# A change to a kernel

A Trainium2 kernel in Tile for eight cores. Each change is traced through the code before it is run; then its result is given, and at the end why.

## The inputs

From the reference program:

~~~python
kernel_name = 'mk_cond_seq_d2_seqx_r4_797be2'
~~~

The reference program's inputs, by name, type and shape, before any split over the cores:

~~~text
x: bfloat16 [8, 256, 256]
cond_256: bfloat16 [8, 64]
fside_BxS_0: bfloat16 [8, 256]
L0_cond_Wd: bfloat16 [128, 256]
L0_cond_bd: bfloat16 [128]
L0_cond_Wu: bfloat16 [256, 128]
L0_cond_bu: bfloat16 [256]
L0_cond_Wdd: bfloat16 [32768, 64]
L0_cond_bdd: bfloat16 [32768]
L0_cond_Wdu: bfloat16 [32768, 64]
L0_cond_bdu: bfloat16 [32768]
L1_cond_W_t1: bfloat16 [256, 64]
L1_cond_b_t1: bfloat16 [256]
L1_cond_W_t2: bfloat16 [256, 256]
L1_cond_b_t2: bfloat16 [256]
L1_cond_W_c: bfloat16 [1536, 256]
L1_cond_b_c: bfloat16 [1536]
L1_cond_W_qkv: bfloat16 [768, 256]
L1_cond_b_qkv: bfloat16 [768]
L1_cond_W_o: bfloat16 [256, 256]
L1_cond_b_o: bfloat16 [256]
L1_cond_W_f1: bfloat16 [1024, 256]
L1_cond_b_f1: bfloat16 [1024]
L1_cond_W_f2: bfloat16 [256, 1024]
L1_cond_b_f2: bfloat16 [256]
~~~

## The kernel

This version passes the check below.

~~~python
from contextlib import ExitStack
import concourse.bass as bass
import concourse.tile as tile
from concourse import mybir
from concourse.libnrt import (
    CoreAddress,
    get_dma_mask_from_physical,
    logical_to_physical_core_id,
)
from concourse.masks import make_identity
BF = mybir.dt.bfloat16
F32 = mybir.dt.float32
ACT = mybir.ActivationFunctionType
ALU = mybir.AluOpType
AX = mybir.AxisListType
ALL8 = ("core_a", "core_b", "hbm")
def input_shard_spec():
    return {
        "x": (ALL8, None, None),
        "fside_BxS_0": (ALL8, None),
        "L0_cond_Wdd": (ALL8, None),
        "L0_cond_Wdu": (ALL8, None),
        "L1_cond_W_c": (ALL8, None),
        "L1_cond_W_f1": (ALL8, None),
        "L1_cond_W_f2": (None, ALL8),
    }
def kernel(tc, ins, outs):
    with tc.sbuf_pool(name="sb", bufs=1) as sb, tc.psum_pool(name="ps", bufs=1) as ps, ExitStack() as stack:
        _body(tc, ins, outs, sb, ps, stack)
def _body(tc, ins, outs, sb, ps, stack):
    nc = tc.nc
    out = outs[0]
    W = {k.split("cond_", 1)[1]: v for k, v in ins.items() if k.startswith("L")}
    x, cond, fside = ins["x"], ins["cond_256"], ins["fside_BxS_0"]
    def T(shape, name, dtype=BF):
        return sb.tile(shape, dtype, name=name)
    def bank(tag, bufs, name, dtype):
        return ps.tile([128, 512 if dtype == F32 else 1024], dtype, name=name, tag=tag, bufs=bufs)
    def gen(name, dtype=F32):
        return bank("g", 7, name, dtype)
    st = sb_ = gen
    recv = T([64, 1024], "recv")
    gout = T([128, 2, 7, 256], "gout")
    rw = T([128, 8, 512], "rw")
    rc = T([128, 8, 384], "rc")
    cc = stack.enter_context(
        tc.collective(replica_groups=[list(range(8))], shared_outs=[recv[:], gout[:], rw[:], rc[:]], sems=5))
    stack.enter_context(tc.manual_schedule(engines={mybir.EngineType.PE, mybir.EngineType.DVE,
                                                    mybir.EngineType.Activation, mybir.EngineType.SP,
                                                    mybir.EngineType.Pool}))
    pid = nc.gpsimd.partition_id()
    vec, act, pe, pool, sync = nc.vector, nc.scalar, nc.tensor, nc.gpsimd, nc.sync
    act.preload_act_table_set("natural_log_exp_and_others")
    cdup = T([8, 2, 64], "cdup")
    hw = T([128, 2, 32, 64], "hw")
    BA = T([128, 128], "BA")
    BT = T([128, 128], "BT")
    VB = T([128, 256], "VB")
    zer = T([128, 512], "zer")
    hblk = T([128, 32], "hblk")
    ident = T([128, 128], "ident")
    ident01 = T([128, 128], "ident01")
    ones = T([128, 128], "ones")
    wqT = T([128, 2, 2, 4, 128], "wqT")
    mpad = T([128, 2, 4, 128], "mpad")
    vaug = T([128, 2, 16, 17], "vaug")
    epst = T([128, 1], "epst", F32)
    cblk = T([128, 2], "cblk")
    make_identity(nc, ident[:])
    vec.memset(zer[:], 0.0)
    vec.memset(BA[:], 0.0)
    vec.memset(hblk[:], 0.0)
    vec.memset(BT[:], 0.0)
    vec.memset(BT[0:4, :].rearrange("p (g e) -> p g e", e=32)[:, :, 16:17], 1.0)
    vec.memset(VB[:], 0.0)
    vec.memset(ones[:], 1.0)
    vec.memset(epst[:], 1e-5)
    vec.memset(cblk[:], 0.0)
    vec.memset(wqT[:], 0.0)
    vec.memset(mpad[:], 0.0)
    vec.memset(vaug[:], 1.0)
    def rows(v, n):
        return v.flatten().rearrange("(r c) -> r c", r=n)
    def nat(name, src, c):
        t = T([128, c, src.shape[1]], name)
        return t, dict(out=t[:], in_=src[:, :].rearrange("(c p) h -> p c h", p=128))
    wsrc = [W["Wdd"][:, :].rearrange("(p s) h -> p s h", s=32),
            W["Wdu"][:, :].rearrange("(p s) h -> p s h", s=32)]
    for sh in range(2):
        for m in range(2):
            eng = sync if m == 0 else act
            eng.dma_start(out=hw[:, m, sh * 16:sh * 16 + 16, :], in_=wsrc[m][:, sh * 16:sh * 16 + 16, :])
    sync.dma_start(out=cdup[:], in_=cond[:, :].unsqueeze(1).to_broadcast([8, 2, 64]))
    wt1, d = nat("wt1", W["W_t1"], 2)
    sync.dma_start(**d)
    wt2, d = nat("wt2", W["W_t2"], 2)
    sync.dma_start(**d)
    xn = T([128, 2, 256], "xn")
    act.dma_start(out=xn[:], in_=x[0].rearrange("(c p) d -> p c d", p=128))
    wcs = T([96, 2, 256], "wcs")
    sync.dma_start(out=wcs[:], in_=W["W_c"][:, :].rearrange("(p t) h -> p t h", t=2))
    pool.dma_start(out=BA[32:33, :].rearrange("p (k h) -> p k h", k=2),
                   in_=cond[bass.ds(pid, 1), :].unsqueeze(1).to_broadcast([1, 2, 64]))
    RB = {}
    r0 = 0
    for nm, src, n in [("b_t1", W["b_t1"][:], 2), ("b_t2", W["b_t2"][:], 2), ("fs", fside[:, :], 2),
                       ("b_c", W["b_c"][:], 12), ("bd", W["bd"][:], 1)]:
        RB[nm] = r0
        pool.dma_start(out=BA[r0:r0 + n, :], in_=rows(src, n))
        r0 += n
    for k, nm in enumerate(("b_o", "b_f2")):
        pool.dma_start(out=BT[72 + 2 * k:74 + 2 * k, :], in_=rows(W[nm][:], 2))
    pool.dma_start(out=BT[64:72, :], in_=rows(W["b_f1"][:], 8))
    wqkv = T([128, 6, 256], "wqkv")
    wqkv_src = W["W_qkv"][:, :].rearrange("(c p) h -> p c h", p=128)
    sync.dma_start(out=wqkv[:, 0:4, :], in_=wqkv_src[:, 0:4, :])
    wbase = T([64, 1024], "wbase")
    bbase = T([64, 1024], "bbase")
    def base_dma(dst, a, b):
        for m, nm in enumerate([a, b]):
            src = W[nm][:, :].flatten() if nm[0] == "W" else W[nm][:]
            sync.dma_start(out=dst[m:64:2, :], in_=src.rearrange("(q f) -> q f", f=1024))
    base_dma(wbase, "Wd", "Wu")
    base_dma(bbase, "bdd", "bdu")
    sync.dma_start(out=VB[0:1, :], in_=rows(W["bu"][:], 1))
    resid = ps.tile([128, 2, 256], F32, name="resid", tag="resid", bufs=1)
    def warm(dst, n):
        for _ in range(n):
            pe.matmul(dst, lhsT=zer[:, 0:128], rhs=zer[:, 0:dst.shape[-1]], start=True, stop=True,
                      skip_group_check=True)
    warm(resid[:].rearrange("p a b -> p (a b)"), 7)
    WT = T([128, 32, 128], "WT")
    hsb = T([128, 32, 32], "hsb")
    def hwt(s0, n, eng, alloc):
        p = alloc(f"phw{s0}", BF)
        for i in range(n):
            for m in range(2):
                pe.transpose(p[64 * m:64 * m + 64, i * 128:(i + 1) * 128], hw[:, m, s0 + i, :], ident[:],
                             tile_position=(0, 64 * m))
        eng(out=WT[:, s0:s0 + n, :].rearrange("p s c -> p (s c)"), in_=p[:, 0:n * 128])
    def hyper(sh):
        p = sb_(f"phs{sh}")
        for j in range(4):
            rhs = WT[:, sh * 16:sh * 16 + 16, j * 32:j * 32 + 32].rearrange("k s c -> k c s")
            pe.matmul(p[32 * j:32 * j + 32, :], lhsT=hblk[:], rhs=rhs, start=True, stop=True,
                      tile_position=(0, 32 * j))
        return act.activation(out=hsb[:, :, sh * 16:sh * 16 + 16], in_=p[:].rearrange("p (c s) -> p c s", s=16),
                              func=ACT.Copy, scale=0.1)
    hwt(0, 8, vec.tensor_copy, st)
    hwt(8, 4, vec.tensor_copy, st)
    hwt(12, 4, act.copy, st)
    pcb = gen("pcb", BF)
    pe.transpose(pcb[:, 0:8], cdup[:].rearrange("b k h -> b (k h)"), ident[0:8, 0:8])
    vec.tensor_copy(out=hblk[0:64, 0:32:4], in_=pcb[0:64, 0:8])
    vec.tensor_copy(out=hblk[64:128, 2:32:4], in_=pcb[64:128, 0:8])
    vec.tensor_scalar(out=ident01[:], in0=ident[:], scalar1=0.1, scalar2=None, op0=ALU.mult)
    hwt(16, 4, vec.tensor_copy, st)
    hwt(20, 4, act.copy, st)
    hwt(24, 4, vec.tensor_copy, st)
    hwt(28, 2, act.copy, st)
    hwt(30, 2, vec.tensor_copy, st)
    hyper(0)
    pxt = st("pxt", BF)
    for dc in range(2):
        for lt in range(2):
            pe.transpose(pxt[:, dc * 256 + lt * 128: dc * 256 + lt * 128 + 128],
                         xn[:, lt, dc * 128:(dc + 1) * 128], ident[:])
    for h in range(2):
        p = gen(f"phs1{h}")
        for j in range(4):
            rhs = WT[:, 16:32, j * 32 + 16 * h:j * 32 + 16 * h + 16].rearrange("k s c -> k c s")
            pe.matmul(p[32 * j:32 * j + 32, 0:256], lhsT=hblk[:], rhs=rhs, start=True, stop=True,
                      tile_position=(0, 32 * j))
        o_, i_ = hsb[:, 16 * h:16 * h + 16, 16:32], p[:, 0:256].rearrange("p (c s) -> p c s", s=16)
        if h == 0:
            vec.tensor_scalar(out=o_, in0=i_, scalar1=0.1, scalar2=None, op0=ALU.mult)
        else:
            last_h = act.activation(out=o_, in_=i_, func=ACT.Copy, scale=0.1)
    pwcs = st("pwcs", BF)
    for kc in range(2):
        for t in range(2):
            pe.transpose(pwcs[:, kc * 192 + t * 96:kc * 192 + t * 96 + 96], wcs[:, t, kc * 128:(kc + 1) * 128],
                         ident[0:96, 0:96])
    fwc = T([128, 384], "fwc")
    act.copy(out=fwc[:].rearrange("p (k c t) -> p k t c", k=2, t=2),
             in_=pwcs[:, 0:384].rearrange("p (k t c) -> p k t c", k=2, t=2))
    pbt = gen("pbt", BF)
    pe.transpose(pbt[:, 0:128], wt1[:].rearrange("p c h -> p (c h)"), ident[:])
    pba = gen("pba", BF)
    pe.transpose(pba[:, 0:128], BA[:], ident[:])
    pt2 = st("pt2", BF)
    for kc in range(2):
        for oc in range(2):
            c = (kc * 2 + oc) * 128
            pe.transpose(pt2[:, c:c + 128], wt2[:, oc, kc * 128:(kc + 1) * 128], ident[:])
    wt1T = T([128, 128], "wt1T")
    vec.tensor_copy(out=wt1T[:], in_=pbt[:, 0:128])
    inc = cc.remote_dma_broadcast_einops(
        recv[:], hsb[:].rearrange("p c s -> p (c s)")[0:128:2, :],
        remote_sem=cc.sems[0], rearrange="R (j S m) f -> S (R j m) f", sizes={"j": 4, "m": 2})
    cc.wait_inc(cc.sems[0], inc, acquire=[recv[:]])
    inc = cc.remote_dma_broadcast_einops(rc[:], fwc[:], remote_sem=cc.sems[4], repeat="R p f -> S p R f")
    cc.wait_inc(cc.sems[4], inc, acquire=[rc[:]])
    wf1, d = nat("wf1", W["W_f1"], 1)
    gated = sync.dma_start(**d)
    tc.add_manual_dep(gated.ins, last_h.ins.name,
                      mybir.DependencyInfo(mybir.DependencyClass.Sync, mybir.DependencyReason.DATA),
                      reason="weights behind the exchange")
    wf2, d = nat("wf2", W["W_f2"], 2)
    sync.dma_start(**d)
    sync.dma_start(out=BT[0:4, :].rearrange("s (g e) -> s g e", e=32)[:, :, 0:16],
                   in_=W["b_qkv"][0:256].rearrange("(s g d) -> s g d", s=4, d=16))
    sync.dma_start(out=BT[76:78, :], in_=rows(W["b_qkv"][512:768], 2))
    sync.dma_start(out=wqkv[:, 4:6, :], in_=wqkv_src[:, 4:6, :])
    wo, d = nat("wo", W["W_o"], 2)
    sync.dma_start(**d)
    bcol = T([128, 32], "bcol", F32)
    def bc(nm, n):
        return bcol[:, RB[nm]:RB[nm] + n]
    vec.tensor_copy(out=cblk[0:64, 0:1], in_=pba[0:64, 32:33])
    vec.tensor_copy(out=cblk[64:128, 1:2], in_=pba[64:128, 32:33])
    vec.tensor_copy(out=bcol[:], in_=pba[:, 0:32])
    wt2T = T([128, 2, 256], "wt2T")
    act.copy(out=wt2T[:].rearrange("p a b -> p (a b)"), in_=pt2[:, 0:512])
    pz = gen("pz")
    pe.matmul(pz[:, 0:2], lhsT=wt1T[:], rhs=cblk[:], start=True, stop=True)
    z = T([128, 2], "z", F32)
    u = T([128, 2], "u")
    vec.tensor_tensor(out=z[:], in0=pz[:, 0:2], in1=bc("b_t1", 2), op=ALU.add)
    def silu2(zt, ut, nm):
        th = T([128, 2], "th" + nm, F32)
        act.activation(out=th[:], in_=zt[:], func=ACT.Exp, scale=-1.0)
        vec.tensor_scalar(out=th[:], in0=th[:], scalar1=1.0, scalar2=None, op0=ALU.add)
        vec.reciprocal(out=th[:], in_=th[:])
        vec.tensor_tensor(out=ut[:], in0=th[:], in1=zt[:], op=ALU.mult)
    bfs = T([128, 2], "bfs", F32)
    vec.tensor_tensor(out=bfs[:], in0=bc("b_t2", 2), in1=bc("fs", 2), op=ALU.add)
    silu2(z, u, "1")
    xT = T([128, 2, 256], "xT")
    act.copy(out=xT[:].rearrange("p a b -> p (a b)"), in_=pxt[:, 0:512])
    ccol = T([128, 12], "ccol", F32)
    wvT = T([128, 2, 256], "wvT")
    pqw = {}
    def wqkvt(kc):
        pq = st(f"pq{kc}", BF)
        for c in range(4):
            pe.transpose(pq[:, c * 128:(c + 1) * 128], wqkv[:, c, kc * 128:(kc + 1) * 128], ident[:])
        pqw[kc] = pq
    def wqe(kc, i):
        act.copy(out=wqT[:, i, kc, :, :].rearrange("p s (g e) -> p (s g) e", e=32)[:, :, 0:16],
                 in_=pqw[kc][:, i * 256:(i + 1) * 256].rearrange("p (g d) -> p g d", d=16))
    def wvt():
        for kc in range(2):
            for c in range(2):
                o = 512 + (kc * 2 + c) * 128
                pe.transpose(pbb[:, o:o + 128], wqkv[:, 4 + c, kc * 128:(kc + 1) * 128], ident[:])
    pe.matmul(resid[:].rearrange("p a b -> p (a b)"), lhsT=ident[:], rhs=xn[:].rearrange("p a b -> p (a b)"),
              start=True, stop=False, skip_group_check=True)
    pl0 = [gen("pl00"), gen("pl01")]
    def l0w(src, idt, first, last):
        for c in range(8):
            n, h = divmod(c, 2)
            pe.matmul(pl0[h][:, n * 64:(n + 1) * 64], lhsT=src[:, c * 128:(c + 1) * 128], rhs=idt[0:64, 0:64],
                      start=(first and n == 0), stop=(last and n == 3), skip_group_check=True)
    l0w(wbase, ident, True, False)
    l0w(bbase, ident01, False, False)
    l0w(recv, ident, False, True)
    wdT = T([128, 2, 32, 4], "wdT")
    wuT = T([128, 32, 8], "wuT")
    def wdu(h, m, cp):
        v = pl0[h][:, 0:256].rearrange("p (n q m) -> p q n m", n=4, q=32)[:, :, :, m]
        cp(out=wdT[:, h, :, :] if m == 0 else wuT[:].rearrange("p q (n h) -> p h q n", h=2)[:, h, :, :], in_=v)
    wdu(0, 0, vec.tensor_copy)
    wdu(1, 0, act.copy)
    wdu(0, 1, vec.tensor_copy)
    wdu(1, 1, act.copy)
    pt = gen("pt")
    for oc in range(2):
        for kc in range(2):
            pe.matmul(pt[:, oc:oc + 1], lhsT=wt2T[:, kc, oc * 128:(oc + 1) * 128], rhs=u[:, kc:kc + 1],
                      start=(kc == 0), stop=(kc == 1))
    z2 = T([128, 2], "z2", F32)
    u2 = T([128, 2], "u2")
    vec.tensor_tensor(out=z2[:], in0=pt[:, 0:2], in1=bfs[:], op=ALU.add)
    th2 = T([128, 2], "th2", F32)
    act.activation(out=th2[:], in_=z2[:], func=ACT.Exp, scale=-1.0)
    vec.tensor_scalar(out=th2[:], in0=th2[:], scalar1=1.0, scalar2=None, op0=ALU.add)
    pd = [gen("pd0"), gen("pd1")]
    wqkvt(0)
    dT = T([128, 256], "dT")
    for lt in range(2):
        for dh in range(2):
            pe.matmul(pd[lt][:, 0:128], lhsT=wdT[:, dh, :, :].rearrange("p q n -> p (q n)"),
                      rhs=xT[:, dh, lt * 128:(lt + 1) * 128], start=(dh == 0), stop=(dh == 1))
    act.activation(out=dT[:, 0:128], in_=pd[0][:, 0:128], func=ACT.Relu, bias=bc("bd", 1))
    wqe(0, 0)
    for lt in range(2):
        pe.matmul(resid[:, lt, :], lhsT=ones[:], rhs=VB[:], start=False, stop=False, skip_group_check=True)
    wqkvt(1)
    warm(gen("wm1")[:], 1)
    vec.tensor_scalar(out=dT[:, 128:256], in0=pd[1][:, 0:128], scalar1=bc("bd", 1), scalar2=0.0, op0=ALU.add,
                      op1=ALU.max)
    vec.reciprocal(out=th2[:], in_=th2[:])
    vec.tensor_tensor(out=u2[:], in0=th2[:], in1=z2[:], op=ALU.mult)
    for lt in range(2):
        pe.matmul(resid[:, lt, :], lhsT=dT[:, lt * 128:(lt + 1) * 128], rhs=wuT[:].rearrange("p q c -> p (q c)"),
                  start=False, stop=False, skip_group_check=True)
    abias = T([128, 4], "abias", F32)
    diag = T([128, 8, 128], "diag")
    def mkdiag(eng, i):
        v = abias[:, i:i + 1] if i < 4 else ccol[:, 4 + i:5 + i]
        eng.tensor_scalar(out=diag[:, i, :], in0=ident[:], scalar1=v, scalar2=None, op0=ALU.mult)
    class LN:
        def __init__(self, nm, gc, bcl, per_lt=False):
            self.per_lt = per_lt
            self.nm, self.gc, self.bcl = nm, gc, bcl
            self.pT = []
            self.src = [resid[:, 0, :], resid[:, 1, :]]
            self.hT = T([128, 2, 256], "hT" + nm)
            self.hn = T([128, 2, 256], "hn" + nm)
            self.dg = T([128, 2, 128], "dg" + nm)
            self.st = T([128, 2, 6], "st" + nm, F32)
            self.mv = T([128, 2, 2], "mv" + nm, F32)
            self.rs = T([128, 2], "rs" + nm, F32)
        def stats(self, lt):
            vec.bn_stats(out=self.st[:, lt, :], in_=self.src[lt])
        def aggr(self, lt):
            vec.bn_aggr(out=self.mv[:, lt, :], in_=self.st[:, lt, :])
        def rstd(self, lt):
            r = self.rs[:, lt:lt + 1]
            act.activation(out=r, in_=self.mv[:, lt, 1:2], func=ACT.Ln, bias=epst[:])
            act.activation(out=r, in_=r, func=ACT.Exp, scale=-0.5)
        def center(self, lt):
            vec.tensor_scalar(out=self.hn[:, lt, :], in0=self.src[lt], scalar1=self.mv[:, lt, 0:1], scalar2=None,
                              op0=ALU.subtract)
        def scale(self, lt):
            vec.tensor_scalar(out=self.dg[:, lt, :], in0=ident[:], scalar1=self.rs[:, lt:lt + 1], scalar2=None,
                              op0=ALU.mult)
        def trans(self, lt):
            self.pT += [gen(f"pT{self.nm}{lt}{d}") for d in range(1 if self.per_lt else 2)]
            for d in range(2):
                pe.matmul(self.slot(lt, d), lhsT=self.hn[:, lt, d * 128:(d + 1) * 128], rhs=self.dg[:, lt, :],
                          start=True, stop=True, skip_group_check=True)
        def slot(self, lt, d):
            b, o = (lt, d) if self.per_lt else (2 * lt + d, 0)
            return self.pT[b][:, o * 128:(o + 1) * 128]
        def head(self):
            self.stats(0)
            self.aggr(0)
            self.rstd(0)
            self.stats(1)
            self.center(0)
            if self.per_lt:
                self.scale(0)
            self.aggr(1)
            self.rstd(1)
            if not self.per_lt:
                self.scale(0)
            self.center(1)
        def evac(self, lt, engs, ds=(0, 1)):
            for d in ds:
                g = ccol[:, self.gc + d:self.gc + d + 1]
                b = ccol[:, self.bcl + d:self.bcl + d + 1]
                o_, i_ = self.hT[:, d, lt * 128:(lt + 1) * 128], self.slot(lt, d)
                if engs[d] is act:
                    act.activation(out=o_, in_=i_, func=ACT.Identity, scale=g, bias=b)
                else:
                    vec.tensor_scalar(out=o_, in0=i_, scalar1=g, scalar2=b, op0=ALU.mult, op1=ALU.add)
    rcf = rc[:].rearrange("p r f -> p (r f)")
    pc = gen("pc")
    warm(pc[:], 1)
    for c in range(12):
        for kc in range(2):
            o = [(u_ // 3) * 384 + kc * 192 + (u_ % 3) * 64 for u_ in (2 * c, 2 * c + 1)]
            for m in range(1 if o[1] - o[0] == 64 else 2):
                sl = slice(0, 128) if o[1] - o[0] == 64 else slice(64 * m, 64 * m + 64)
                pe.matmul(pc[sl, c:c + 1], lhsT=rcf[:, o[m]:o[m] + sl.stop - sl.start], rhs=u2[:, kc:kc + 1],
                          start=(kc == 0), stop=(kc == 1), tile_position=(0, 64 * m) if sl.stop - sl.start == 64 else None)
    ln1 = LN("a", 0, 2)
    wqe(0, 1)
    wqe(1, 0)
    wqe(1, 1)
    warm(gen("wm0")[:], 1)
    ln1.head()
    vec.tensor_tensor(out=ccol[:], in0=pc[:, 0:12], in1=bc("b_c", 12), op=ALU.add)
    ln1.trans(0)
    wf2T = T([128, 8, 256], "wf2T")
    woT = T([128, 2, 256], "woT")
    def wot(p):
        for kc in range(2):
            for oc in range(2):
                c = (kc * 2 + oc) * 128
                pe.matmul(p[:, c:c + 128], lhsT=wo[:, oc, kc * 128:(kc + 1) * 128], rhs=diag[:, 4 + oc, :],
                          start=True, stop=True)
        vec.tensor_copy(out=woT[:].rearrange("p a b -> p (a b)"), in_=p[:])
    pfw = st("pfw", BF)
    for kc in range(2):
        pe.transpose(pfw[:, kc * 128:(kc + 1) * 128], wf1[:, 0, kc * 128:(kc + 1) * 128], ident[:])
    for oc in range(2):
        pe.transpose(pfw[:, 256 + oc * 128:384 + oc * 128], wf2[:, oc, :], ident[:])
    pbb = gen("pbb", BF)
    pe.transpose(pbb[:, 0:128], BT[:], ident[:])
    for i in (6, 7):
        mkdiag(pool, i)
    p0 = [gen("pqk00"), gen("pqk01")]
    wvt()
    bbf = T([128, 6], "bbf", F32)
    bqk = T([128, 4], "bqk", F32)
    bvc = bbf[:, 4:6]
    ln1.scale(1)
    ln1.evac(0, (act, vec))
    ln1.trans(1)
    vec.tensor_copy(out=bqk[:], in_=pbb[:, 0:4])
    vec.tensor_copy(out=bbf[:], in_=pbb[:, 72:78])
    ln1.evac(1, (act, vec))
    act.copy(out=wvT[:].rearrange("p a b -> p (a b)"), in_=pbb[:, 512:1024])
    x1s = T([128, 256], "x1s", F32)
    vec.tensor_copy(out=x1s[:], in_=resid[:, 1, :])
    pool.tensor_tensor(out=abias[:], in0=ccol[:, 8:12], in1=bbf[:, 0:4], op=ALU.mult)
    for i in (4, 5, 0, 1, 2, 3):
        mkdiag(pool, i)
    hT = ln1.hT
    qk = T([128, 4, 2, 256], "qk")
    qA = T([128, 4, 256], "qA")
    osb = T([128, 2, 256], "osb")
    E = {}
    pqk = {}
    def proj(s, parts=(0, 1)):
        b = bqk[:, s:s + 1]
        def one(p, i, a=0, b=256):
            for kc in range(2):
                pe.matmul(p[:, i * 256 + a:i * 256 + b], lhsT=wqT[:, i, kc, s, :], rhs=hT[:, kc, a:b],
                          start=(kc == 0), stop=(kc == 1))
        if s == 0:
            for lt in range(2):
                for i in range(2):
                    one(p0[i], i, lt * 128, lt * 128 + 128)
                if lt == 0:
                    warm(pa2[:, 256:512], 1)
            for i in range(2):
                o_, i_ = qk[:, s, i, :], p0[i][:, i * 256:(i + 1) * 256]
                if i == 0:
                    act.activation(out=o_, in_=i_, func=ACT.Identity, bias=b)
                else:
                    vec.tensor_scalar(out=o_, in0=i_, scalar1=b, scalar2=None, op0=ALU.add)
        else:
            if 0 in parts:
                pqk[s] = gen(f"pqk{s}")
            for i in parts:
                one(pqk[s], i)
    def qke(s, eng=None):
        if eng is vec:
            vec.tensor_scalar(out=qk[:, s, :, :].rearrange("p a b -> p (a b)"), in0=pqk[s][:],
                              scalar1=bqk[:, s:s + 1], scalar2=None, op0=ALU.add)
            return
        act.activation(out=qk[:, s, :, :].rearrange("p a b -> p (a b)"), in_=pqk[s][:], func=ACT.Identity,
                       bias=bqk[:, s:s + 1])
    def smax(s, g, n=0):
        p = sb_(f"pS{s}{g}")
        if n:
            warm(p[:], n)
        for qt in range(2):
            pe.matmul(p[:, qt * 256:(qt + 1) * 256], lhsT=qk[32 * g:32 * g + 32, s, 0, qt * 128:(qt + 1) * 128],
                      rhs=qk[32 * g:32 * g + 32, s, 1, :], start=True, stop=True, tile_position=(32 * g, 0))
        vec.tensor_reduce(out=mpad[:, :, s, 32 * g + 16:32 * g + 17].rearrange("p a b -> p (a b)"),
                          in_=p[:].rearrange("p (a b) -> p a b", b=256), axis=AX.X, op=ALU.max, negate=True)
    pvt = []
    def vproj():
        p = gen("pv")
        for lt in range(2):
            o_ = p[:, lt * 256:(lt + 1) * 256]
            for kc in range(2):
                pe.matmul(o_, lhsT=hT[:, kc, lt * 128:(lt + 1) * 128], rhs=wvT[:, kc, :], start=(kc == 0),
                          stop=(kc == 1))
        pvt.append(p)
    def vev():
        act.copy(out=vaug[:, :, :, 0:16], in_=pvt[0][:].rearrange("p (l h d) -> p l h d", l=2, d=16))
    pqa = {}
    def qaug(s, lo=0, hi=128, n=0, ev=True):
        p = gen(f"pqa{s}{lo}")
        if n:
            warm(p[:, 256:512], n)
        pos = None if hi - lo == 128 else (0, lo)
        pe.matmul(p[lo:hi, 0:256], lhsT=ident[:, lo:hi], rhs=qk[:, s, 0, :], start=True, stop=False,
                  skip_group_check=True, tile_position=pos)
        for qt in range(2):
            pe.matmul(p[lo:hi, qt * 128:(qt + 1) * 128], lhsT=mpad[:, qt, s, lo:hi], rhs=ident[:], start=False,
                      stop=(qt == 1), skip_group_check=True, tile_position=pos)
        pqa[s, lo] = p
        if ev:
            qae(s, lo, hi)
    def qae(s, lo=0, hi=128, cp=act.copy):
        cp(out=qA[lo:hi, s, :], in_=pqa[s, lo][lo:hi, 0:256])
    pst = {}
    def expo(s, g, n=0, ev=True):
        p = st(f"pst{s}{g}")
        if n:
            warm(p[:], n)
        for kt in range(2):
            pe.matmul(p[:, kt * 256:(kt + 1) * 256], lhsT=qk[32 * g:32 * g + 32, s, 1, kt * 128:(kt + 1) * 128],
                      rhs=qA[32 * g:32 * g + 32, s, :], start=True, stop=True, tile_position=(32 * g, 0))
        pst[s, g] = p
        if ev:
            ee(s, g)
    def ee(s, g):
        p = pst[s, g]
        e = T([128, 2, 256], f"E{s}{g}")
        act.activation(out=e[:].rearrange("p a b -> p (a b)"), in_=p[:], func=ACT.Exp, scale=0.25)
        E[s, g] = e
    def av(s, n=0, ev=True, gs=(0, 1, 2, 3)):
        if 0 in gs:
            p = gen(f"po{s}")
            if n:
                warm(p[:], n)
            pav[s] = p[:, 0:256].rearrange("p (a b c) -> p a b c", a=2, b=4)
        po = pav[s]
        for g in gs:
            for qt in range(2):
                for kt in range(2):
                    pe.matmul(po[:, qt, g, 0:17], lhsT=E[s, g][:, kt, qt * 128:(qt + 1) * 128],
                              rhs=vaug[:, kt, s * 4 + g, :], start=(kt == 0), stop=(kt == 1))
        if ev:
            ave(s)
    pav = {}
    def ave(s):
        po = pav[s]
        rc = T([128, 2, 4, 1], f"rc{s}", F32)
        vec.reciprocal(out=rc[:], in_=po[:, :, :, 16:17])
        vec.tensor_tensor(
            out=osb[:, :, s * 64:(s + 1) * 64].rearrange("p q (h d) -> p q h d", d=16),
            in0=po[:, :, :, 0:16], in1=rc[:].to_broadcast([128, 2, 4, 16]), op=ALU.mult)
    a2b = T([128, 256], "a2b")
    pa2 = gen("pa2")
    proj(0)
    pe.matmul(pa2[:, 0:256], lhsT=ones[:], rhs=diag[:, 6:8, :].rearrange("p a b -> p (a b)"), start=True, stop=True)
    vproj()
    fw = T([128, 512], "fw")
    act.copy(out=fw[:], in_=pfw[:, 0:512])
    inc = cc.remote_dma_broadcast_einops(rw[:], fw[:], remote_sem=cc.sems[3], repeat="R p f -> S p R f")
    cc.wait_inc(cc.sems[3], inc, acquire=[rw[:]])
    vev()
    act.copy(out=a2b[:], in_=pa2[:, 0:256])
    for k in range(4):
        pool.tensor_tensor(out=wf2T[:, 2 * k:2 * k + 2, :], in0=rw[:, 2 * k:2 * k + 2, 256:512],
                           in1=a2b[:].unsqueeze(1).to_broadcast([128, 2, 256]), op=ALU.mult)
    x1h = T([128, 2, 256], "x1h")
    pool.tensor_copy(out=x1h[:, 0, :], in_=x1s[:])
    pool.tensor_tensor(out=x1h[:, 1, :], in0=x1s[:], in1=x1h[:, 0, :], op=ALU.subtract)
    smax(0, 0)
    smax(0, 1)
    proj(1)
    qke(1)
    smax(0, 2)
    smax(0, 3)
    proj(2)
    qaug(0, 0, 64)
    qke(2)
    smax(1, 0)
    smax(1, 1)
    expo(0, 0)
    expo(0, 1, ev=False)
    qaug(0, 64, 128)
    ee(0, 1)
    smax(1, 2)
    smax(1, 3)
    expo(0, 2, 1)
    expo(0, 3)
    smax(2, 0)
    smax(2, 1)
    proj(3)
    qaug(1)
    qke(3)
    smax(2, 2)
    smax(2, 3)
    expo(1, 0)
    expo(1, 1)
    smax(3, 0, 2)
    smax(3, 1)
    expo(1, 2)
    expo(1, 3, ev=False)
    qaug(2)
    ee(1, 3)
    smax(3, 2)
    smax(3, 3)
    expo(2, 0, 1)
    expo(2, 1)
    qaug(3, 0, 64, 1, False)
    expo(2, 2)
    expo(2, 3)
    qaug(3, 64, 128, 0, False)
    qae(3, 0, 64, vec.tensor_copy)
    qae(3, 64, 128, vec.tensor_copy)
    expo(3, 0)
    expo(3, 1)
    pw = gen("pwo")
    wot(pw)
    av(0, 0, False, (0, 1))
    expo(3, 2)
    expo(3, 3)
    av(0, 0, True, (2, 3))
    av(1, ev=False)
    oT = T([128, 2, 256], "oT")
    ln2 = LN("b", 4, 6, per_lt=True)
    gT = T([128, 2, 8, 128], "gT")
    x3 = T([128, 2, 256], "x3")
    pf = {}
    def f1bias(lt, hf):
        pf.setdefault(lt, []).append(gen(f"pff{lt}{hf}"))
        pe.matmul(pf[lt][hf][:], lhsT=BT[:],
                  rhs=ident[:, 64 + 4 * hf:64 + 4 * hf + 4].unsqueeze(2).to_broadcast([128, 4, 128]),
                  start=True, stop=False, skip_group_check=True)
    def otr(kc):
        ps_ = [gen(f"pot{kc}{lt}", BF) for lt in range(2 if kc else 1)]
        for lt in range(2):
            p = ps_[lt * kc]
            pe.transpose(p[:, lt * 128:lt * 128 + 128], osb[:, lt, kc * 128:(kc + 1) * 128], ident[:])
        return ps_
    def oproj(kc):
        for lt, dst in ((0, resid[:, 0, :]), (1, pr1[:, 0:256])):
            pe.matmul(dst, lhsT=oT[:, kc, lt * 128:(lt + 1) * 128], rhs=woT[:, kc, :], start=False,
                      stop=(kc == 1), skip_group_check=True)
    av(2, ev=False)
    ave(1)
    ave(2)
    av(3)
    po = otr(0)
    act.activation(out=oT[:, 0, :], in_=po[0][:, 0:256], func=ACT.Identity, bias=bvc[:, 0:1])
    pr1 = sb_("pr1")
    for k in range(2):
        pe.matmul(pr1[:, 0:256], lhsT=ident[:], rhs=x1h[:, k, :], start=(k == 0), stop=False, skip_group_check=True)
    for dst in (resid[:, 0, :], pr1[:, 0:256]):
        pe.matmul(dst, lhsT=ones[:], rhs=diag[:, 0:2, :].rearrange("p a b -> p (a b)"), start=False,
                  stop=False, skip_group_check=True)
    pb2 = gen("pb2")
    pe.matmul(pb2[:, 0:256], lhsT=ones[:], rhs=diag[:, 2:4, :].rearrange("p a b -> p (a b)"), start=True, stop=True)
    po = otr(1)
    vec.tensor_scalar(out=oT[:, 1, 0:128], in0=po[0][:, 0:128], scalar1=bvc[:, 1:2], scalar2=None, op0=ALU.add)
    act.activation(out=oT[:, 1, 128:256], in_=po[1][:, 128:256], func=ACT.Identity, bias=bvc[:, 1:2])
    b2b = T([128, 256], "b2b", F32)
    act.copy(out=b2b[:], in_=pb2[:, 0:256])
    oproj(0)
    oproj(1)
    f1bias(0, 0)
    f1bias(0, 1)
    f1bias(1, 0)
    f1bias(1, 1)
    ln2.src[1] = pr1[:, 0:256]
    ln2.head()
    nc.scalar.preload_act_table(ACT.Gelu_apprx_tanh)
    def f1(lt, hfs=(0, 1), kcs=(0, 1)):
        for hf in hfs:
            for kc in kcs:
                for c in range(4):
                    ff = hf * 4 + c
                    pe.matmul(pf[lt][hf][:, c * 128:(c + 1) * 128], lhsT=rw[:, ff, kc * 128:(kc + 1) * 128],
                              rhs=ln2.hT[:, kc, lt * 128:(lt + 1) * 128], start=False, stop=(c == 3 and kc == 1),
                              skip_group_check=True)
            if 1 in kcs:
                act.activation(out=gT[:, lt, hf * 4:hf * 4 + 4, :].rearrange("p a b -> p (a b)"),
                               in_=pf[lt][hf][:], func=ACT.Gelu_apprx_tanh)
    def f2(lt):
        dst = resid[:, 0, :] if lt == 0 else pr1[:, 0:256]
        for c in range(8):
            pe.matmul(dst, lhsT=gT[:, lt, c, :], rhs=wf2T[:, c, :], start=False, stop=(c == 7),
                      skip_group_check=True)
        vec.tensor_tensor(out=x3[:, lt, :], in0=dst, in1=b2b[:], op=ALU.add)
    warm(gen("wm")[:], 1)
    ln2.trans(0)
    ln2.evac(0, (vec, vec), (0,))
    ln2.scale(1)
    ln2.evac(0, (vec, vec), (1,))
    f1(0, (0,), (0,))
    ln2.trans(1)
    ln2.evac(1, (vec, vec))
    f1(0, (0,), (1,))
    f1(0, (1,))
    f1(1)
    f2(0)
    f2(1)
    for lt in range(2):
        act.dma_start(out=out[0, lt * 128:(lt + 1) * 128, :], in_=x3[:, lt, :])
    for arm in tc.SwitchCoreId([mybir.EngineType.Pool, mybir.EngineType.SP], n=256):
        rank = arm.logical % 8
        node = arm.node_id_4
        base = arm.logical - rank
        p0 = logical_to_physical_core_id(base, node)
        if rank == 0:
            total = 0
            for r in range(1, 8):
                pr = logical_to_physical_core_id(base + r, node)
                total += bin(get_dma_mask_from_physical(pr, p0)).count("1")
            for lt in range(2):
                cc.wait_inc(cc.sems[1 + lt], total, acquire=[gout[:, lt, :, :]])
                sync.dma_start(out=out[1:8, lt * 128:(lt + 1) * 128, :].rearrange("r p d -> p r d"),
                               in_=gout[:, lt, :, :])
        else:
            tgt = CoreAddress.from_physical(p0)
            for lt in range(2):
                cc.remote_dma(gout[:, lt, rank - 1, :], x3[:, lt, :], remote_sem=cc.sems[1 + lt], pid=tgt.pnc,
                              routing_id=tgt.rid, dma_engine_mask=get_dma_mask_from_physical(arm.pa.phys, p0))
~~~

## The check

Each version is built for the chip and then run in the instruction-level simulator with its race detector on. The run must end, and the outputs must be finite and agree with the reference within bounds. A version can fail by a data race, a semaphore race, a deadlock, NaN or inf, wrong values, a read of memory that it has not written, or a refusal by the build. The simulator fills memory that was never written with NaN and refuses most reads of bytes that still belong to an earlier tile. Tile gives a tile its slot at its first write; tiles of one tag take their slots in the order in which the code first writes them, while other ready work may be reordered; a deadlock over slots is found when the kernel is built.

## Change 1, to the kernel above

~~~diff
--- before.py
+++ after.py
@@ -386,13 +386,13 @@
     ln1.trans(0)
     wf2T = T([128, 8, 256], "wf2T")
     woT = T([128, 2, 256], "woT")
-    def wot(p):
-        for kc in range(2):
-            for oc in range(2):
-                c = (kc * 2 + oc) * 128
-                pe.matmul(p[:, c:c + 128], lhsT=wo[:, oc, kc * 128:(kc + 1) * 128], rhs=diag[:, 4 + oc, :],
-                          start=True, stop=True)
-        vec.tensor_copy(out=woT[:].rearrange("p a b -> p (a b)"), in_=p[:])
+    def wot(p, kc):
+        for oc in range(2):
+            c = (kc * 2 + oc) * 128
+            pe.matmul(p[:, c:c + 128], lhsT=wo[:, oc, kc * 128:(kc + 1) * 128], rhs=diag[:, 4 + oc, :],
+                      start=True, stop=True)
+        if kc == 1:
+            vec.tensor_copy(out=woT[:].rearrange("p a b -> p (a b)"), in_=p[:])
     pfw = st("pfw", BF)
     for kc in range(2):
         pe.transpose(pfw[:, kc * 128:(kc + 1) * 128], wf1[:, 0, kc * 128:(kc + 1) * 128], ident[:])
@@ -507,28 +507,41 @@
         e = T([128, 2, 256], f"E{s}{g}")
         act.activation(out=e[:].rearrange("p a b -> p (a b)"), in_=p[:], func=ACT.Exp, scale=0.25)
         E[s, g] = e
-    def av(s, n=0, ev=True, gs=(0, 1, 2, 3)):
-        if 0 in gs:
-            p = gen(f"po{s}")
-            if n:
-                warm(p[:], n)
-            pav[s] = p[:, 0:256].rearrange("p (a b c) -> p a b c", a=2, b=4)
-        po = pav[s]
-        for g in gs:
-            for qt in range(2):
-                for kt in range(2):
-                    pe.matmul(po[:, qt, g, 0:17], lhsT=E[s, g][:, kt, qt * 128:(qt + 1) * 128],
-                              rhs=vaug[:, kt, s * 4 + g, :], start=(kt == 0), stop=(kt == 1))
-        if ev:
-            ave(s)
+    E3 = {}
+    p3 = {}
+    def expo3(pair, sep):
+        p3[pair] = [gen(f"pst3{pair}{qt}") for qt in range(2)]
+        for ph in range(2):
+            for kt in range(2):
+                for i in range(2):
+                    g, qt = 2 * pair + i, i ^ ph
+                    o = (i * 2 + kt) * 128
+                    pe.matmul(p3[pair][qt][:, o:o + 128],
+                              lhsT=qk[32 * g:32 * g + 32, 3, 1, kt * 128:(kt + 1) * 128],
+                              rhs=qA[32 * g:32 * g + 32, 3, qt * 128:(qt + 1) * 128], start=True, stop=True,
+                              tile_position=(32 * g, 0))
+            if ph == 0:
+                sep()
+    def ee3(pair, qt):
+        e = T([128, 2, 2, 128], f"E3{pair}{qt}")
+        act.activation(out=e[:].rearrange("p a b c -> p (a b c)"), in_=p3[pair][qt][:], func=ACT.Exp, scale=0.25)
+        E3[pair, qt] = e
     pav = {}
-    def ave(s):
-        po = pav[s]
-        rc = T([128, 2, 4, 1], f"rc{s}", F32)
-        vec.reciprocal(out=rc[:], in_=po[:, :, :, 16:17])
-        vec.tensor_tensor(
-            out=osb[:, :, s * 64:(s + 1) * 64].rearrange("p q (h d) -> p q h d", d=16),
-            in0=po[:, :, :, 0:16], in1=rc[:].to_broadcast([128, 2, 4, 16]), op=ALU.mult)
+    def av(lt, s):
+        if s == 0:
+            p = gen(f"po{lt}")
+            pav[lt] = p[:].rearrange("p (h c) -> p h c", c=32)
+        for g in range(4):
+            for kt in range(2):
+                l = E[s, g][:, kt, lt * 128:(lt + 1) * 128] if s < 3 else E3[g // 2, lt][:, g % 2, kt, :]
+                pe.matmul(pav[lt][:, s * 4 + g, 0:17], lhsT=l, rhs=vaug[:, kt, s * 4 + g, :], start=(kt == 0),
+                          stop=(kt == 1))
+    def ave(lt, kc):
+        po = pav[lt][:, 8 * kc:8 * kc + 8, :]
+        rc = T([128, 8, 1], f"rc{lt}{kc}", F32)
+        vec.reciprocal(out=rc[:], in_=po[:, :, 16:17])
+        vec.tensor_tensor(out=osb[:, lt, kc * 128:(kc + 1) * 128].rearrange("p (h d) -> p h d", d=16),
+                          in0=po[:, :, 0:16], in1=rc[:].to_broadcast([128, 8, 16]), op=ALU.mult)
     a2b = T([128, 256], "a2b")
     pa2 = gen("pa2")
     proj(0)
@@ -582,25 +595,27 @@
     ee(1, 3)
     smax(3, 2)
     smax(3, 3)
-    expo(2, 0, 1)
+    expo(2, 0)
     expo(2, 1)
     qaug(3, 0, 64, 1, False)
     expo(2, 2)
     expo(2, 3)
-    qaug(3, 64, 128, 0, False)
+    qaug(3, 64, 128, 1, False)
     qae(3, 0, 64, vec.tensor_copy)
     qae(3, 64, 128, vec.tensor_copy)
-    expo(3, 0)
-    expo(3, 1)
     pw = gen("pwo")
-    wot(pw)
-    av(0, 0, False, (0, 1))
-    expo(3, 2)
-    expo(3, 3)
-    av(0, 0, True, (2, 3))
-    av(1, ev=False)
+    expo3(0, lambda: wot(pw, 0))
+    ee3(0, 0)
+    expo3(1, lambda: wot(pw, 1))
+    ee3(1, 0)
+    ee3(0, 1)
+    ee3(1, 1)
+    av(0, 0)
+    av(0, 1)
+    ave(0, 0)
+    av(0, 2)
     oT = T([128, 2, 256], "oT")
-    ln2 = LN("b", 4, 6, per_lt=True)
+    ln2 = LN("b", 4, 6)
     gT = T([128, 2, 8, 128], "gT")
     x3 = T([128, 2, 256], "x3")
     pf = {}
@@ -609,43 +624,62 @@
         pe.matmul(pf[lt][hf][:], lhsT=BT[:],
                   rhs=ident[:, 64 + 4 * hf:64 + 4 * hf + 4].unsqueeze(2).to_broadcast([128, 4, 128]),
                   start=True, stop=False, skip_group_check=True)
-    def otr(kc):
-        ps_ = [gen(f"pot{kc}{lt}", BF) for lt in range(2 if kc else 1)]
-        for lt in range(2):
-            p = ps_[lt * kc]
-            pe.transpose(p[:, lt * 128:lt * 128 + 128], osb[:, lt, kc * 128:(kc + 1) * 128], ident[:])
-        return ps_
-    def oproj(kc):
-        for lt, dst in ((0, resid[:, 0, :]), (1, pr1[:, 0:256])):
-            pe.matmul(dst, lhsT=oT[:, kc, lt * 128:(lt + 1) * 128], rhs=woT[:, kc, :], start=False,
-                      stop=(kc == 1), skip_group_check=True)
-    av(2, ev=False)
-    ave(1)
-    ave(2)
-    av(3)
-    po = otr(0)
-    act.activation(out=oT[:, 0, :], in_=po[0][:, 0:256], func=ACT.Identity, bias=bvc[:, 0:1])
-    pr1 = sb_("pr1")
-    for k in range(2):
-        pe.matmul(pr1[:, 0:256], lhsT=ident[:], rhs=x1h[:, k, :], start=(k == 0), stop=False, skip_group_check=True)
-    for dst in (resid[:, 0, :], pr1[:, 0:256]):
+    def otr(lt, kc):
+        p = gen(f"pot{lt}{kc}", BF)
+        pe.transpose(p[:, 0:128], osb[:, lt, kc * 128:(kc + 1) * 128], ident[:])
+        o_ = oT[:, kc, lt * 128:(lt + 1) * 128]
+        act.activation(out=o_, in_=p[:, 0:128], func=ACT.Identity, bias=bvc[:, kc:kc + 1])
+    x2 = [resid[:, 0, :], None]
+    def oproj(lt, kc):
+        pe.matmul(x2[lt], lhsT=oT[:, kc, lt * 128:(lt + 1) * 128], rhs=woT[:, kc, :], start=False,
+                  stop=(kc == 1), skip_group_check=True)
+    def obias(dst):
         pe.matmul(dst, lhsT=ones[:], rhs=diag[:, 0:2, :].rearrange("p a b -> p (a b)"), start=False,
                   stop=False, skip_group_check=True)
+    def x1add(k):
+        pe.matmul(pr1[:, 0:256], lhsT=ident[:], rhs=x1h[:, k, :], start=(k == 0), stop=False, skip_group_check=True)
+    obias(x2[0])
+    av(0, 3)
+    ave(0, 1)
+    pr1 = sb_("pr1")
+    x2[1] = ln2.src[1] = pr1[:, 0:256]
+    x1add(0)
+    av(1, 0)
+    otr(0, 0)
+    av(1, 1)
+    ave(1, 0)
+    av(1, 2)
+    otr(0, 1)
+    x1add(1)
+    obias(x2[1])
+    oproj(0, 0)
+    av(1, 3)
+    ave(1, 1)
     pb2 = gen("pb2")
     pe.matmul(pb2[:, 0:256], lhsT=ones[:], rhs=diag[:, 2:4, :].rearrange("p a b -> p (a b)"), start=True, stop=True)
-    po = otr(1)
-    vec.tensor_scalar(out=oT[:, 1, 0:128], in0=po[0][:, 0:128], scalar1=bvc[:, 1:2], scalar2=None, op0=ALU.add)
-    act.activation(out=oT[:, 1, 128:256], in_=po[1][:, 128:256], func=ACT.Identity, bias=bvc[:, 1:2])
     b2b = T([128, 256], "b2b", F32)
+    oproj(0, 1)
+    otr(1, 0)
     act.copy(out=b2b[:], in_=pb2[:, 0:256])
-    oproj(0)
-    oproj(1)
     f1bias(0, 0)
+    ln2.stats(0)
+    ln2.aggr(0)
+    otr(1, 1)
+    oproj(1, 0)
     f1bias(0, 1)
+    oproj(1, 1)
+    ln2.rstd(0)
+    ln2.center(0)
+    ln2.scale(0)
+    ln2.stats(1)
     f1bias(1, 0)
+    ln2.trans(0)
+    ln2.aggr(1)
+    ln2.rstd(1)
+    ln2.evac(0, (vec, act))
+    ln2.center(1)
+    ln2.scale(1)
     f1bias(1, 1)
-    ln2.src[1] = pr1[:, 0:256]
-    ln2.head()
     nc.scalar.preload_act_table(ACT.Gelu_apprx_tanh)
     def f1(lt, hfs=(0, 1), kcs=(0, 1)):
         for hf in hfs:
@@ -664,16 +698,10 @@
             pe.matmul(dst, lhsT=gT[:, lt, c, :], rhs=wf2T[:, c, :], start=False, stop=(c == 7),
                       skip_group_check=True)
         vec.tensor_tensor(out=x3[:, lt, :], in0=dst, in1=b2b[:], op=ALU.add)
-    warm(gen("wm")[:], 1)
-    ln2.trans(0)
-    ln2.evac(0, (vec, vec), (0,))
-    ln2.scale(1)
-    ln2.evac(0, (vec, vec), (1,))
-    f1(0, (0,), (0,))
+    f1(0, kcs=(0,))
     ln2.trans(1)
     ln2.evac(1, (vec, vec))
-    f1(0, (0,), (1,))
-    f1(0, (1,))
+    f1(0, kcs=(1,))
     f1(1)
     f2(0)
     f2(1)
~~~

### Trace

1. Hunks, in order.
 - `wot(p, kc)` now does one kc per call; the `woT` copy runs only at kc 1. It touches `pw`, `wo`, `diag[:, 4:6]` and `woT`.
 - Exponent tiles of s = 3 become `p3[pair][qt]` (tag g) and `E3` in SBUF. `av(lt, s)` and `ave(lt, kc)` are now per query half.
 - Warm counts move: `expo(2, 0)` loses one, `qaug(3, 64, 128, 1, False)` gains one. The calls are regrouped and `ln2` drops `per_lt`.
 - `otr`, `oproj` and `obias` are per half, `x1add` is per `k`, and the ln2 calls are interleaved with `f1bias`.
 - The final `wm` warm goes, and `f1(0)` is split by kc only.

2. `wot`. Does `woT` get complete data? `expo3(0, lambda: wot(pw, 0))` writes columns 0:256 and `expo3(1, lambda: wot(pw, 1))` writes 256:512. The copy follows the second. Every matmul has start and stop, so clearing the bank's bits between calls costs no sum. The first use of `woT` is `oproj(0, 0)`, issued later.

3. `expo3`, indices. For pair 0, ph 0: i=0 gives g=0, qt=0; i=1 gives g=1, qt=1. Ph 1: i=0 gives qt=1; i=1 gives qt=0. Offset `(i * 2 + kt) * 128` takes 0, 128, 256, 384, and each tile receives all four: i=0 in one phase, i=1 in the other. All 512 columns are therefore written before `ee3` reads `p3[pair][qt][:]`. The view `[128, 2, 2, 128]` is (i, kt, q), and `av` takes `E3[g // 2, lt][:, g % 2, kt, :]`. For g=3, lt=1 that is pair 1, i=1, tile qt=1, which agrees. `E[s, g]` is asked for only with s < 3, and all of those exist.

4. `expo3`, row tiles. Bank qt=1 is written by row group 32 in ph 0 and by row group 0 in ph 1. Can the two meet? The Trainium skill's PSUM page says that different row tiles must not write one bank at once and that the hardware does not arbitrate. Within a phase, the two row groups alternate (in ph 0 row 0 → bank 0, row 32 → bank 1), so each bank has one row group. Between phases `sep()` issues two matmuls with 128-row weights `wo[:, oc, ...]`. These occupy every row group, so they cannot run beside either row tile, and matmuls finish in program order. Pair 1 does the same with rows 64 and 96 and `wot(pw, 1)`. The `if ph == 0: sep()` line closes it.

5. `qaug(3, 64, 128, 1, False)`. The warm writes columns 256:512 on all partitions; the sums then start anew in 0:256 at partitions 64:128. `qae` reads only that rectangle. `expo(2, 0)` without its warm still writes both 256-column halves. Nothing is lost.

6. `av`. `pav[lt]` is 16 heads of 32 columns, 512 fp32, one bank. Each head's kt 0 / kt 1 pair is adjacent, so a later start clears bits only of finished heads. `ave(0, 0)` has VectorE read heads 0..7 while `av(0, 2)` has PE write heads 8..11 of that bank. Is this a collision? Tile tracks overlaps by bank within a tensor and orders two engines there, so the writes wait. `ave(lt, kc)` needs s = 2kc and 2kc+1: `ave(0, 0)` follows `av(0, 1)`, `ave(0, 1)` follows `av(0, 3)`, `ave(1, 0)` follows `av(1, 1)`, `ave(1, 1)` follows `av(1, 3)`. Columns `kc * 128` hold 8 heads of 16, the old layout. One PSUM tensor input per instruction; legal.

7. Slots of tag g, seven of them. First writes from here: p3 00, 01, pwo, p3 10, 11, po0, pr1, po1, pot00, pot01, pb2, pot10, pff00, pot11, pff01, pff10, pTb00, pTb01, pff11, pTb10, pTb11. Strict rotation would put pot11 on pr1's slot, and pr1 lives to `f2(1)`. In the printed old code pff11 was likewise the seventh after pr1 and pr1 outlived it, yet that version builds, so any free slot is taken.
 - p3 00 and 01: the earlier pst2x and pqa3x tiles are freed by exps and copies issued earlier.
 - po1: p3 ×4, pwo, po0 and pr1 may fill all seven. The four `ee3` calls and the `woT` copy are issued earlier and need only earlier PE work.
 - pot10: pr1, pot00, pot01, pb2 and perhaps po0, po1; the readers are all issued before.
 - pff11: pr1, pff00, pff01, pff10, pTb00, pTb01 are six, and this makes seven. pb2 was freed by the `b2b` copy and pot11 by its activation, both issued earlier.
 - pTb10 and pTb11: two slots are needed with pr1 and four pff held. They come from pTb00 and pTb01, whose reader `ln2.evac(0, (vec, act))` is issued before. It needs `trans(0)` and, on its queues, `aggr(1)` and `rstd(1)`, which wait for `oproj(1, 1)`, ahead of `trans(0)` on PE. No cycle.

8. Output projection. `otr(lt, kc)` transposes `osb[:, lt, kc half]` and writes `oT[:, kc, lt half]` with bias `bvc[:, kc:kc + 1]`, as in the old mapping. `oproj(0, 0)` follows `otr(0, 0)`, `oproj(0, 1)` follows `otr(0, 1)`, and likewise for lt = 1. `x2[1]` is set before `obias(x2[1])`.
 pr1 starts at `x1add(0)` with start=True; `x1add(1)`, `obias` and two `oproj` accumulate with no other start in that bank. resid half 0 gets `obias(x2[0])` and two `oproj`, no start. Each bias enters once.

9. ln2. `stats(0)` comes after `oproj(0, 1)`, so half 0 is complete; `stats(1)` after `oproj(1, 1)`, with `ln2.src[1]` set at pr1's creation. Half 0: aggr, rstd, center, scale, then trans. Half 1: aggr, rstd, center, scale, then `trans(1)`. Without `per_lt`, `slot` gives b = 2·lt + d, and trans(0) appends entries 0 and 1, trans(1) entries 2 and 3, so the indices fit.
 The activation part of `evac(0)` is Identity and the Ln/Exp pairs precede the Gelu table preload. Identity needs no special set.

10. `f1(0, kcs=(0,))` adds kc 0 into both pff0x tiles after their bias start; `trans(1)` starts in other banks; `f1(0, kcs=(1,))` completes them and runs Gelu. `f1(1)` follows `evac(1)` and `f1bias(1, 1)`. `f2` uses `gT` and `b2b`, both written earlier. All eight c chunks remain.

11. Names and space. `rc{lt}{kc}`, `E3{pair}{qt}` and `pst3…` collide with no remaining tile; the `rc` inside `ave` is local. Four E3 tiles of 1024 bytes replace four of the same size. No call to `head`, old `otr(kc)` or `expo(3, …)` remains for ln2 or s = 3. No remote wait or send changes.

12. Weighing. No fault was found. The riskiest access is the second phase of `expo3`, another row group writing the same bank; the full-height matmuls called by `sep()` close it. Next is the exact fit of seven slots at `f1bias(1, 1)`, closed by the earlier issue of the `b2b` copy and pot11's activation. The forecast is a pass.

Verdict before the run: it passes the check (chance of passing: 86 in 100).

### Result

The version failed with a data race.

~~~text
concourse.bass_interp.WorkerRaceCondition: Worker process crashed during simulation: 1 (exit code 1), 2 (exit code 1), 3 (exit code 1), 4 (exit code 1), 5 (exit code 1), 6 (exit code 1), 7 (exit code 1), 8 (exit code 1)
Worker 1 raised bass_rust.PsumBankConflict: PSUM bank conflict (core 0): PE WRITE(pst301_734) and the earlier PE WRITE(pst301_734) both use PSUM bank 1, partitions 0-31, and nothing orders them: the earlier instruction is PE instruction #602 and engine PE is only synchronized with PE instructions through #582. PSUM collision: two Tensor Engine matmuls from different row tiles (stationary operands at SBUF partitions 32 and 0, tiling mode 32x128) write the same PSUM bank quadrant (partitions 0-127 and 0-127) without ordering. The PE array runs different row tiles of one tiling mode concurrently; [cut]
Prior Instruction I-738 :  PE Matmult out=[dt.float32@pst301_734_set+384:[[512, 128], [1, 128]]] in=[dt.bfloat16@qA_521_set+33664:[[1024, 32], [1, 128]], dt.bfloat16@qk_520_set+67456:[[2048, 32], [1, 128]]] start_tensor_calc=True stop_tensor_calc=True tile_size=(32, 128) tile_position=(32, 0) ldweights=False  layer=timed_kernel
Current Instruction I-741 :  PE Matmult out=[dt.float32@pst301_734_set:[[512, 128], [1, 128]]] in=[dt.bfloat16@qA_521_set+896:[[1024, 32], [1, 128]], dt.bfloat16@qk_520_set+1792:[[2048, 32], [1, 128]]] start_tensor_calc=True stop_tensor_calc=True tile_size=(32, 128) tile_position=(0, 0) ldweights=False  layer=timed_kernel
Prior Instruction Traceback:
File "kernel.py", line 29, in kernel
_body(tc, ins, outs, sb, ps, stack)
File "kernel.py", line 607, in _body
expo3(0, lambda: wot(pw, 0))
File "kernel.py", line 519, in expo3
pe.matmul(p3[pair][qt][:, o:o + 128],
Current Instruction Tracebac
~~~

## Trying a fix

The message names two writes of `pst301`, in PSUM bank 1. I-738, PE instruction #602, is `expo3(0, ...)` at ph 0, i 1, kt 1: row tile 32, offset 384. I-741 is ph 1, i 0, kt 0: row tile 0, offset 0. `qt = i ^ ph` with `p3[pair][qt]` sends both row tiles to one bank. Only the two matmuls of `wot(pw, 0)` stand between; the detector has PE synchronized through #582 only, so it takes them for no ordering. The message is cut after the concurrency sentence. Pair 1 has the same slip with rows 64 and 96. A repair can keep each bank to one row tile. Indexing the banks by i does so for both pairs; `ee3` then gathers a query half from two banks, keeping `E3` and `av` unchanged.

~~~diff
--- before.py
+++ after.py
@@ -516,6 +516,6 @@
                 for i in range(2):
                     g, qt = 2 * pair + i, i ^ ph
-                    o = (i * 2 + kt) * 128
-                    pe.matmul(p3[pair][qt][:, o:o + 128],
+                    o = (qt * 2 + kt) * 128
+                    pe.matmul(p3[pair][i][:, o:o + 128],
                               lhsT=qk[32 * g:32 * g + 32, 3, 1, kt * 128:(kt + 1) * 128],
                               rhs=qA[32 * g:32 * g + 32, 3, qt * 128:(qt + 1) * 128], start=True, stop=True,
@@ -525,5 +525,7 @@
     def ee3(pair, qt):
         e = T([128, 2, 2, 128], f"E3{pair}{qt}")
-        act.activation(out=e[:].rearrange("p a b c -> p (a b c)"), in_=p3[pair][qt][:], func=ACT.Exp, scale=0.25)
+        for i in range(2):
+            act.activation(out=e[:, i, :, :].rearrange("p b c -> p (b c)"),
+                           in_=p3[pair][i][:, qt * 256:(qt + 1) * 256], func=ACT.Exp, scale=0.25)
         E3[pair, qt] = e
     pav = {}
~~~

Each `p3` bank now takes four matmuls of one row tile, at offsets 0, 128, 256 and 384, so no cross-row pair remains. Each `E3` tile is filled by two exponents of 256 columns. The `p3` tiles live until `ee3(pair, 1)`, still issued before `av(0, 0)`; four of them with `pwo`, `po0` and `pr1` make seven, which fits. SBUF space is unchanged. The remaining risk is a later fault hidden by the early stop, so a pass is likely. Chance of passing: 86 in 100.

The patched version passed the check.

The run confirms that the check accepts one row tile per `p3` bank, in both pairs; the patched version was not run on a chip. It cures the fault by layout and adds no wait. It costs one more activation per `E3` tile, four becoming eight, and both banks of a pair are now held until `ee3(pair, 1)`. The phases and the `sep()` calls stay, though the bank rule no longer needs the latter.

## Why change 1 failed

The rule that decides is that different row tiles of one tiling mode run concurrently, so queue order does not order their writes to one bank quadrant. It is in the message, and the Trainium skill's PSUM page agrees that software must synchronise them. Before the change `expo` took one tile per (s, g), hence one row group per bank.

Whether a chip would be harmed is unclear: the skill's TensorE page reports matmuls that start and end in program order, and full-height ones intervene.

The trace in hindsight. Step 4 went wrong. It found the right hazard and closed it with "These occupy every row group, so they cannot run beside either row tile, and matmuls finish in program order." It assumed that intervening full-height matmuls count as synchronisation and cited no source for that. The PSUM page that it did cite leaves the synchronisation of row tiles to software, and on TensorE `sep()` issues only matmuls, with no drain and no wait for the first phase (the `woT` copy in `wot(pw, 1)` runs on VectorE).

The printed code also showed the contrast: in the passing kernel `expo` and `smax` give each tile a single row group for their `tile_position=(32 * g, 0)` matmuls, while `p3[pair][qt]` takes two. The patched version returns to that rule.

Step 12 repeated the false closure. Step 7 also erred at pot10, where it says that "the readers are all issued before": the `b2b` copy that reads pb2 is issued after `otr(1, 0)`, and pr1 is read until `f2(1)`. The six tiles it names still leave a seventh slot, so its conclusion holds.

To carry over. When a change lets different row tiles of one tiling mode (stationary operands at different start partitions) write one PSUM bank in the same quadrant, give each row tile its own bank or look for a drain or a completion wait between them; full-height matmuls in between on the same queue did not count for the check.
